# A change to a kernel

A Trainium2 kernel in raw Bass. Each change is traced through the code before it is run; then its result is given, and at the end why.

## The inputs

From the reference program:

~~~python
kernel_name = 'mk_xattn_seq_d4_seqx_r8_592f67'
~~~

The reference program's inputs, by name, type and shape:

~~~text
x: float32 [32, 64, 256]
ctx_2048: float32 [32, 64, 256]
mask_BxS2_ik0: int32 [32, 64]
mask_BxS2_bf1: bool [32, 64]
L0_xattn_ln1_scale: float32 [256]
L0_xattn_ln1_offset: float32 [256]
L0_xattn_wq1: float32 [256, 2048]
L0_xattn_bq1: float32 [2048]
L0_xattn_wk1: float32 [256, 2048]
L0_xattn_bk1: float32 [2048]
L0_xattn_wv1: float32 [256, 2048]
L0_xattn_bv1: float32 [2048]
L0_xattn_wo1: float32 [2048, 256]
L0_xattn_bo1: float32 [256]
L0_xattn_bias_k1: float32 [1, 1, 16, 128]
L0_xattn_bias_v1: float32 [1, 1, 16, 128]
L0_xattn_ln2_scale: float32 [256]
L0_xattn_ln2_offset: float32 [256]
L0_xattn_wq2: float32 [256, 2048]
L0_xattn_bq2: float32 [2048]
L0_xattn_wk2: float32 [256, 2048]
L0_xattn_bk2: float32 [2048]
L0_xattn_wv2: float32 [256, 2048]
L0_xattn_bv2: float32 [2048]
L0_xattn_wo2: float32 [2048, 256]
L0_xattn_bo2: float32 [256]
L0_xattn_bias_k2: float32 [1, 1, 16, 128]
L0_xattn_bias_v2: float32 [1, 1, 16, 128]
L0_xattn_ln_mlp_scale: float32 [256]
L0_xattn_ln_mlp_offset: float32 [256]
L0_xattn_w_fc1: float32 [256, 1024]
L0_xattn_b_fc1: float32 [1024]
L0_xattn_w_fc2: float32 [1024, 256]
L0_xattn_b_fc2: float32 [256]
L1_xattn_q_w: float32 [256, 256]
L1_xattn_q_b: float32 [256]
L1_xattn_kv_w: float32 [256, 512]
L1_xattn_kv_b: float32 [512]
L1_xattn_out_w: float32 [256, 256]
L1_xattn_out_b: float32 [256]
L1_xattn_postnorm_w: float32 [256]
L1_xattn_mlp_w1: float32 [256, 1024]
L1_xattn_mlp_b1: float32 [1024]
L1_xattn_mlp_w2: float32 [1024, 256]
L1_xattn_mlp_b2: float32 [256]
L2_xattn_ln1_w: float32 [256]
L2_xattn_ln1_b: float32 [256]
L2_xattn_q_w: float32 [256, 256]
L2_xattn_q_b: float32 [256]
L2_xattn_k_w: float32 [256, 256]
L2_xattn_k_b: float32 [256]
L2_xattn_v_w: float32 [256, 256]
L2_xattn_v_b: float32 [256]
L2_xattn_cproj_w: float32 [256, 256]
L2_xattn_cproj_b: float32 [256]
L2_xattn_ln2_w: float32 [256]
L2_xattn_ln2_b: float32 [256]
L2_xattn_fc_w: float32 [256, 1024]
L2_xattn_fc_b: float32 [1024]
L2_xattn_proj_w: float32 [1024, 256]
L2_xattn_proj_b: float32 [256]
L3_xattn_Wg: float32 [32, 64]
L3_xattn_bg: float32 [32]
L3_xattn_Wtheta: float32 [32, 64]
L3_xattn_btheta: float32 [32]
L3_xattn_Wphi: float32 [32, 64]
L3_xattn_bphi: float32 [32]
L3_xattn_Wz: float32 [64, 32]
L3_xattn_bz: float32 [64]
L3_xattn_gamma: float32 [64]
L3_xattn_beta: float32 [64]
~~~

## The kernel

This version passes the check below. Parts that the changes do not touch are left out, as marked.

~~~python
import math
from contextlib import ExitStack
import numpy as np
import concourse.bass as bass
from concourse import mybir
from concourse.alu_op_type import AluOpType as ALU
F32 = mybir.dt.float32
F32R = mybir.dt.float32r
I32 = mybir.dt.int32
U8 = mybir.dt.uint8
BF16 = mybir.dt.bfloat16
ACT = mybir.ActivationFunctionType
AX = mybir.AxisListType
P = 128
NB, SEQ, D = 32, 64, 256
TOK = NB * SEQ
TILES = TOK // P
KT = D // P
FF = 4 * D
FT = FF // P
CH = 512
NCH = TOK // CH
TPC = CH // P
BPC = CH // SEQ
H0, DH0 = 16, 128
H1, DH1 = 16, 16
HPT = P // DH1
NHP = H0 // 2
# ... lines 29 to 31 left out
PACK = 2048
PCOLS = PACK + 8
NPACK = 2 * NHP + 8
# ... lines 35 to 45 left out
ARENA = 12432
# ... lines 47 to 50 left out
        self.sem, self.base = sem, base
    def at(self, n):
        return n + (self.base + 1)
class Stage:
    def __init__(self, sem, ahead):
        self.sem, self.total, self.ahead = sem, ahead, ahead
# ... lines 57 to 60 left out
def build(nc, wpack, ctxT, ctx_tok, x_in, mask1, mask2, cols_in, rows_in, vb_in, out, spill):
    ctx = ExitStack()
    with ctx:
        def sb(name, cols, dt=F32):
            return ctx.enter_context(nc.sbuf_tensor(name, [P, cols], dt))
        def semaphore(name):
            return ctx.enter_context(nc.semaphore(name))
        owned = {e: [] for e in ("pe", "act", "dve", "pool")}
        def stages(owner, ahead, names):
            got = []
            for name in names.split():
                s = Stage(semaphore(name), ahead)
# ... lines 73 to 76 left out
        def cut(t, k):
            return t.rearrange("p (k n) -> p k n", k=k)
        def many(t, n):
            return t.rearrange("p (k a) -> p k a", a=1).to_broadcast([P, t.shape[1], n])
        def each(t, k):
            return t.rearrange("p (a n) -> p a n", a=1).to_broadcast([P, k, t.shape[1]])
        x_sb = cut(sb("x_sb", TILES * D)[:, :], TILES)
        ch = [sb(f"ch{i}", 2 * KT * TOK, F32R)[:, :] for i in range(2)]
        cT, hT = ([cut(t[:, s * KT * TOK:(s + 1) * KT * TOK], KT) for t in ch] for s in range(2))
        W = [[sb(f"W{b}{i}", PACK, F32R)[:, :] for i in range(2)] for b in range(2)]
        raw = sb("raw", PCOLS)
# ... lines 88 to 92 left out
        arena = sb("arena", ARENA)
        small = sb("small", 256)
        brow = sb("brow", D)[:, :]
        ps = ctx.enter_context(nc.psum_tensor("ps", [P, 8, 512], F32))
        def carve(tensor, sizes):
            at, got = 0, []
            for n in sizes:
                got.append(tensor[:, at:at + n])
# ... lines 101 to 107 left out
            return rows[:, ROWS.index(name), :]
        ident = col("ident", 0, P)
        s_cols, s_rows, s_raw, s_vb, s_hb, s_mask, s_spill, s_back, s_out = (
# ... lines 111 to 117 stand in the diff
        def settled(e):
            e.sem_inc(s_turn, 1)
        s_turn = semaphore("s_turn")
        def split3(e, dst, lhs, rhs, start, stop):
            for n, (a, b) in enumerate(((0, 0), (0, 1), (1, 0))):
                last = e.matmul(dst, lhs[a], rhs[b], start=start and n == 0, stop=stop and n == 2,
                                skip_group_check=True)
            return last
        (w_used,) = (s.phase(NPACK) for s in stages("", 0, "w_used"))
        (w_lo,) = stages("pool", 2, "w_lo")
        (v_diff,) = stages("pool", 2, "v_diff")
        w_lo, v_diff = (s.phase(NPACK) for s in (w_lo, v_diff))
# ... lines 130 to 140 stand in the diff
            if n >= NPAIR:
# ... lines 142 to 186 stand in the diff
            e.wait_ge(s_raw, n * 16)
            e.activation(W[n % 2][0][:, a], raw[:, a], ACT.Copy).then_inc(f_hi.sem, 1)
        def piece_dve(e, n, nth, k):
            a = quarter(k)
            e.wait_ge(f_hi.sem, f_hi.at(nth * F_PIECES + k))
            e.tensor_tensor(W[n % 2][1][:, a], raw[:, a], W[n % 2][0][:, a].bitcast(F32), ALU.subtract).then_inc(f_lo.sem, 1)
            if k == F_PIECES - 1:
                e.wait_ge(f_lo.sem, piece(nth, k))
                e.wait_ge(w_lo.sem, w_lo.at(n - 1))
                e.sem_inc(w_lo.sem, 1)
        def piece(nth, k):
            return f_lo.at(nth * F_PIECES + k)
        def sp_loads(e):
            x_tiles = x_in.rearrange("(t p) d -> p t d", p=P)
            ctx_cols = ctxT.rearrange("(k p) n -> p k n", p=P)
            def chunk_x(c):
                e.dma_start(x_sb[:, c * TPC:(c + 1) * TPC, :], x_tiles[:, c * TPC:(c + 1) * TPC, :]).then_inc(s_x[c], 16)
# ... lines 204 to 241 stand in the diff
            e.wait_ge(s_ctx[c], 16)
            for k in range(KT):
                e.activation(cT[0][:, k, a], ctxraw[:, k, a], ACT.Copy).then_inc(c_hi.sem, 1)
        def context_dve(e, c):
            a = slice(c * CH, (c + 1) * CH)
            for k in range(KT):
                e.wait_ge(c_hi.sem, c_hi.at(c * KT + k))
                e.tensor_tensor(cT[1][:, k, a], ctxraw[:, k, a], cT[0][:, k, a].bitcast(F32), ALU.subtract).then_inc(c_lo.sem, 1)
        N = dict(zip("st ag var sq r1 r2 r3 r4 x lo".split(),
# ... lines 251 to 266 left out
        class Parts:
            def __init__(self, pe, act, dve, pool):
                self.pe, self.act, self.dve, self.pool = pe, act, dve, pool
        class Norm:
# ... lines 271 to 282 left out
            def split(self, e, c, l=0):
                e.wait_ge(self.s["lo"].sem, self.s["lo"].at(l * (NCH * KT) + c * KT + (KT - 1)))
# ... lines 285 to 372 left out
            def act_x(self, e, c, half):
# ... lines 374 to 380 left out
                for j in (2 * half, 2 * half + 1):
# ... lines 382 to 384 left out
                    else:
                        ins = e.activation(xn[:, j, :], xt, ACT.Identity, scale=rstd[:, j:j + 1],
                                           bias=nmean[:, j:j + 1] if kind == "layer" else col("rms", KT))
# ... lines 388 to 409 left out
                    e.wait_ge(self.s["hi"].sem, self.s["hi"].at((l * NCH + c) * KT + k))
                    e.tensor_tensor(hT[1][:, k, bass.ds(c * CH, CH)], tn[:, k, :],
                                                      hT[0][:, k, bass.ds(c * CH, CH)].bitcast(F32), ALU.subtract).then_inc(self.s["lo"].sem, 1)
# ... lines 413 to 441 left out
            def act_part(self, e, c, banks, part, l=0):
                s, g, k = self.s, l * NCH + c, part % KT
                if part < KT:
                    e.wait_ge(s["T"].sem, s["T"].at(g * KT + k))
                    e.wait_ge(s["lo"].sem, s["lo"].at(g * KT - 1))
                    settled(e)
                    e.activation(tn[:, k, :], ps[:, banks[k], :], ACT.Identity,
                                              bias=self.affine(l, KT + k), scale=self.affine(l, k)).then_inc(s["ev"].sem, 1)
                else:
                    e.wait_ge(s["ev"].sem, s["ev"].at(g * KT + k))
                    e.activation(hT[0][:, k, bass.ds(c * CH, CH)], tn[:, k, :], ACT.Copy).then_inc(s["hi"].sem, 1)
# ... lines 453 to 457 left out
        qs, ks, vs, sm, pts = got[0:2], *([cut(g, k) for g in got[a:b]] for a, b, k in ((2, 4, BPC), (4, 6, TPC), (6, 7, TPC), (7, 9, TPC)))
# ... lines 459 to 467 left out
        a_k, a_q, a_V, a_S, a_T, a_O, a_wo = (
            semaphore("a_" + s) for s in "keys queries values scores probsT heads out".split())
        a_ke, a_qe, a_exp, a_pt, a_oh = (
            semaphore("a_" + s) for s in "keys_copied queries_copied exp probs_copied heads_hi".split())
        a_kb, a_ve, a_mx, a_sub, a_sum, a_rec, a_nrm, a_ol, a_acc = (
            semaphore("a_" + s) for s in "bias_key values_copied max sub sum recip normed heads_lo added".split())
        none_ok, first_mean, first_half = (semaphore(n) for n in ("none_ok", "first_mean", "first_half"))
        BS, BT, BO = (4, 5), 6, 6
# ... lines 476 to 483 left out
        def pack_ready(e, t, k):
            if t // NCH == 0:
                e.wait_ge(f_lo.sem, f_lo.at(k))
            else:
                e.wait_ge(w_lo.sem, w_lo.at(t // NCH))
# ... lines 489 to 496 left out
        def pe_norm(e, t, first):
            n = norm_turn(t, 1, 2)
            if n is not None and (n[0] == 0) == first:
                if first:
                    wait(e, a_ol, two(t - 1, 1))
                else:
                    e.wait_ge(a_sub, two(t, 1))
                norm0.pe(e, n[1], norm_bank(n[0]), n[0])
        def pe_scores(e, t):
# ... lines 506 to 510 left out
            for h in range(2):
                e.wait_ge(a_ke, two(t, h))
                e.wait_ge(a_qe, two(t, h))
                wait(e, a_sub, two(t - 1, h))
# ... lines 515 to 526 left out
        def pe_first_keys(e):
            w, x = W[0], [a[:, :, 0:CH] for a in cT]
            cell = lambda k, h: slice((2 + k) * D + h * DH0, (2 + k) * D + (h + 1) * DH0)
            e.wait_ge(f_hi.sem, f_hi.at(0))
# ... lines 531 to 538 left out
            pack_ready(e, 0, 0)
            for h in range(2):
                for k in range(KT):
# ... lines 542 to 566 stand in the diff
            wait(e, a_ol, two(t - 1, 1))
            n = norm_turn(t, 1, 2)
            if n is not None and n[0] == 0:
                e.wait_ge(norm0.s["ev"].sem, norm0.s["ev"].at(n[1] * KT + KT - 1))
            for n in range(TPC):
# ... lines 572 to 588 stand in the diff
        def pe_attend(e):
            e.wait_ge(none_ok, 1)
            for n in range(WARM):
                e.matmul(ps[:, 7, 0:P], none, none, start=True, stop=True)
            for t in range(-1, STEPS):
                u = t + 1
                last = u == STEPS
# ... lines 596 to 602 stand in the diff
                    continue
                if u == 0:
                    pe_first_keys(e)
                else:
                    if u % NCH == 0:
                        pack_ready(e, u, 0)
# ... lines 609 to 615 stand in the diff
                    e.wait_ge(first_half, 1)
                    norm0.pe(e, 0, BS)
                pe_norm(e, t, True)
# ... lines 619 to 633 stand in the diff
                    wait(e, a_acc, two(t - 1, h))
                    pe_project(e, u, 0, hT, 2 + h, h).then_inc(a_q, 1)
                if t >= 0:
# ... lines 637 to 639 left out
        def pe_last_out(e):
# ... lines 641 to 647 left out
        def act_probs(e, t):
            e.wait_ge(a_T, t + 1)
            src = cut(ps[:, BT, :], TPC)
            for h in range(2):
                wait(e, a_O, two(t - 1, h))
# ... lines 653 to 656 left out
        def act_heads(e, t):
            wait(e, a_wo, two(t - 1, 1))
            e.wait_ge(a_O, two(t, 1))
            for h in range(2):
                e.activation(head_split(h, 0), head_cells(h), ACT.Identity, bias=head_col(t, 3, h)).then_inc(a_oh, 1)
        def act_keys(e, u):
            if u % NCH == 0:
                bias_ready(e, u)
            for h in range(2):
                wait(e, a_S, two(u - 1, h))
                e.wait_ge(a_k, two(u, h))
                e.activation(ks[h][:, :, key_slots(h)], cut(ps[:, h, :], BPC), ACT.Identity,
                             bias=head_col(u, 1, h)).then_inc(a_ke, 1)
        def act_attend(e):
# ... lines 671 to 680 left out
            for t in range(-1, STEPS):
# ... lines 682 to 685 left out
                if t >= 0:
                    for h in range(2):
                        cells = sm[:, :, h * KEYS0:(h + 1) * KEYS0]
                        e.wait_ge(a_sub, two(t, h))
                        e.activation(cells, cells, ACT.Exp, scale=1.0 / math.sqrt(DH0)).then_inc(a_exp, 1)
                if last:
                    e.activation(spare, col("one"), ACT.Gelu)
                    e.wait_ge(a_q, two(t, 1))
# ... lines 694 to 707 left out
                    act_norm(e, t, range(KT, 2 * KT))
                for h in range(2):
                    wait(e, a_S, two(t, h))
# ... lines 711 to 725 stand in the diff
            act_heads(e, STEPS - 1)
            piece_act(e, NPAIR + 1, 2, 2)
        def act_piece(k):
            def run(e):
                if k == F_PIECES - 1:
                    pack_read(e, NPAIR - 1)
                piece_act(e, NPAIR + 1, 2, k)
            return run
        def dve_piece(k):
            return lambda e: piece_dve(e, NPAIR + 1, 2, k)
        def dve_heads(e, t, h):
            e.wait_ge(a_oh, two(t, 1))
            wait(e, a_wo, two(t - 1, 1))
            for b in range(2):
                ins = e.scalar_tensor_tensor(head_split(h, 1)[:, :, b, :], head_cells(h)[:, :, b, :], head_col(t, 3, h),
                                             head_split(h, 0)[:, :, b, :].bitcast(F32), ALU.add, ALU.subtract)
            ins.then_inc(a_ol, 1)
        def dve_shift(e, t, h):
            cells = cut(ps[:, BS[h], 0:TPC * KEYS0], TPC)
            e.wait_ge(a_S, two(t, h))
            e.tensor_reduce(amax[h], cells, axis=AX.X, op=ALU.max).then_inc(a_mx, 1)
            e.wait_ge(a_mx, two(t, h))
            wait(e, a_T, t)
            e.tensor_tensor(sm[:, :, h * KEYS0:(h + 1) * KEYS0], cells, many(amax[h], KEYS0), ALU.subtract).then_inc(a_sub, 1)
        def dve_scale(e, t):
            e.wait_ge(a_exp, two(t, 1))
            e.tensor_reduce(asum, sm.rearrange("p n (h k) -> p (n h) k", h=2), axis=AX.X, op=ALU.add).then_inc(a_sum, 1)
# ... lines 753 to 755 left out
            keys = sm[:, :, 1:1 + 2 * SEQ].rearrange("p n (h k) -> p n h k", h=2)
            inv = arec.rearrange("p (n h a) -> p n h a", h=2, a=1).to_broadcast([P, TPC, 2, SEQ])
            e.tensor_tensor(keys, keys, inv, ALU.mult).then_inc(a_nrm, 1)
        def dve_add(e, t, banks):
            l, c = t // LAYER, t % NCH
            for j in range(2):
                e.wait_ge(a_wo, two(t, j))
                if t % LAYER < NCH:
                    e.wait_ge(norm0.x_plus.sem, norm0.x_plus.at(l * NCH + c))
# ... lines 765 to 770 stand in the diff
            else:
                e.wait_ge(a_acc, two(l * LAYER - NCH + c, 1))
            norm0.dve_stats(e, c, l)
        def dve_attend(e):
# ... lines 775 to 778 left out
            first_dve(e, 0)
            norm0.dve_newton(e, 0)
# ... lines 781 to 788 stand in the diff
                last = u == STEPS
                if t >= 0:
# ... lines 791 to 803 left out
                if u % NCH == 0:
                    bias_ready(e, u)
                    wait(e, a_S, two(t, 1))
                    for h in range(2):
                        at = 0 if h == 0 else SEQ
                        ins = e.tensor_copy(ks[h][:, :, at:at + 1], each(head_col(u, 2, h), BPC))
                    ins.then_inc(a_kb, 1)
                if t >= 1:
                    dve_add(e, t - 1, (2, 3))
                lo = norm_turn(t, 1, 2)
# ... lines 814 to 834 stand in the diff
                    norm0.dve_x(e, turn[1], turn[0])
                if lo is not None and lo[0]:
                    norm0.dve_lo(e, lo[1], lo[0])
        def dve_last_heads(e):
            for h in range(2):
                dve_heads(e, STEPS - 1, h)
        def dve_last_out(e):
            piece_dve(e, NPAIR + 1, 2, 2)
            dve_add(e, STEPS - 1, BS)
        def nothing(e, t=None):
            return None
        def pool_attend(e):
# ... lines 847 to 849 left out
            e.tensor_copy(hbias[0], raw[:, PACK:PCOLS]).then_inc(hb_ok, 1)
            pair_bias(e, 0)
# ... lines 852 to 858 left out
            norm0.pool_row(e, 1, row("bo1"))
            pair_columns(e, 1)
# ... lines 861 to 872 stand in the diff
        def by_chunks(chunk):
            def run(e):
# ... lines 875 to 880 left out
        gelu, resid = arena[:, 0:2 * CH], cut(arena[:, 2 * CH:2 * CH + TILES * D], TILES)
        gelu = cut(gelu, 2)
# ... lines 883 to 887 left out
        def mlp(which, func, norm, nxt, out_row, residual, seam, front, behind):
# ... lines 889 to 897 left out
            nth = None if seam is None else next(FAST)
# ... lines 899 to 922 left out
            def result(e, c):
# ... lines 924 to 927 left out
                e.tensor_tensor(x_sb[:, tiles, :], ps[:, b:b + 2, :].rearrange("p b (t d) -> p (b t) d", d=D),
                                base[:, tiles, :], ALU.add).then_inc(s["res"].sem, 1)
# ... lines 930 to 1046 left out
        G = H1 // 2
        PW = 2 * DH1
# ... lines 1049 to 1081 left out
        def narrow(layer, norm, nxt, qb, kb, vb, out_row, mask, before, behind, then):
            own = layer == 1
            nk = 2 * SEQ if own else SEQ
            UB = 1 if own else 2
# ... lines 1086 to 1094 left out
            BT, BP, BJ = (4, 5), (6,) if own else (5, 6), (7, 5) if own else (7, 4)
            S_done, T_done, P_done, J_in, A_out, V_out, kv_done = (
                semaphore(f"h{layer}_{n}") for n in "scores probsT values filled act_out dve_out keysvalues".split())
            max_done, sub_done, exp_done, sum_done, inv_done, nrm_done, p_copied, hi_done, lo_done, x_bias, sel_done, b_split, v_zero = (
                semaphore(f"h{layer}_{n}") for n in "max sub exp sum inv nrm copied hi lo xbias sel bsplit vzero".split())
# ... lines 1100 to 1179 left out
            both = [x.rearrange("p (s k n) -> p s k n", s=2, k=KT) for x in ch]
# ... lines 1181 to 1255 left out
            def pe_scores(e, u):
# ... lines 1257 to 1265 left out
                for j in range(G // KT):
                    cells = ps[:, j, 0:KT * P].rearrange("p (k n) -> p k n", k=KT)
                    i, at = u // (NU // 4), u % (NU // 4) * UB * SEQ
                    keys = maskb[PW * j:PW * j + 4, at:at + UB * SEQ]
# ... lines 1270 to 1280 left out
            def pe_transpose(e, u):
                e.wait_ge(nrm_done, u + 1)
                wait(e, p_copied, u)
                for half in range(2):
                    use = slots.last_in(BT[half], min(u + 2, NU))
                    if use is not None:
                        e.wait_ge(*out_of(use))
                    if BT[half] in BP:
                        wait(e, lo_done, min(u, NU - 3))
                    for n in range(4):
                        ins = e.transpose(ps[:, BT[half], n * P:(n + 1) * P], t[u % 3][:, 4 * half + n, :], ident)
                ins.then_inc(T_done, 1)
            def pe_values(e, u):
                h, r = u // UH, u % UH
                e.wait_ge(p_copied, u + 1)
                wait(e, lo_done, u)
                if u == 0:
                    e.wait_ge(*out_of(("row",)))
                e.wait_ge(*out_of(("v", h, r // 2 if own else 0)))
                if not own and u == NU - 3:
                    e.wait_ge(*out_of(("out", last_outs[NU])))
                for k in range(KT):
                    for half in range(2):
                        for b in range(UB):
                            for j in range(G // KT):
                                rows_b = slice(b * nk, (b + 1) * nk)
                                ins = e.matmul(ps[j * PW:(j + 1) * PW, values_banks(u)[b], k * SEQ:(k + 1) * SEQ],
                                               v[h % 2][half][rows_b, r, k * P + j * PW:k * P + (j + 1) * PW],
                                               pt[rows_b, j * KT + k, half * SEQ:(half + 1) * SEQ],
                                               start=half == 0, stop=half == 1, skip_group_check=True)
                ins.then_inc(P_done, 1)
# ... lines 1312 to 1350 left out
            def act_use(e, use):
# ... lines 1352 to 1357 left out
                if use[0] == "q":
# ... lines 1359 to 1363 left out
                    for m in range(KT):
                        for half, part in enumerate(("even", "odd")):
                            ins = e.activation(qz[h % 2][:, m, :, half, :], cut(bank[:, m * HT:(m + 1) * HT], 4), ACT.Identity,
                                               bias=qbias[layer - 1][half][:, m:m + 1], scale=col(part))
                elif use[0] == "v":
# ... lines 1369 to 1373 left out
                    for half in range(2):
                        d = slice(half * DH1, (half + 1) * DH1)
                        src = bank.rearrange("p (m g d) -> p m g d", m=2, g=G)[:, :, :, d]
# ... lines 1377 to 1478 left out
            def dve_lo(e, w):
                _, _, cells, to = values_of(w)
# ... lines 1481 to 1495 left out
            def dve(e):
# ... lines 1497 to 1502 left out
                for u in range(NU):
# ... lines 1504 to 1511 left out
                    e.tensor_tensor(t[u % 3].rearrange("p (j k) (b n) -> p j (k b) n", k=KT, n=nk), cells, m4,
                                    ALU.subtract).then_inc(sub_done, 1)
# ... lines 1514 to 1553 left out
            def pool_split(e, i):
                n = pack + 1
                if i == 0:
                    e.wait_ge(s_raw, n * 16)
                    pack_read(e, n - 2)
                    e.tensor_copy(W[n % 2][0], raw[:, 0:PACK]).then_inc(p_hi.sem, 1)
                else:
                    a = quarter(i - 1)
                    e.wait_ge(p_hi.sem, p_hi.at(nth_pool))
                    ins = e.tensor_tensor(W[n % 2][1][:, a], raw[:, a], W[n % 2][0][:, a].bitcast(F32), ALU.subtract)
                    if i == F_PIECES:
                        ins.then_inc(w_lo.sem, 1)
            def pool_keys(e, h, i):
                if i == 0:
# ... lines 1568 to 1574 stand in the diff
                                        x[i][:, :, h * HT:(h + 1) * HT].bitcast(F32).rearrange("p k (u n) -> p k u n", n=SEQ))
                if i == 1:
                    ins.then_inc(kv_done, 1)
# ... lines 1578 to 1622 left out
        mlp0, mlp0_start, mlp0_part = mlp(0, ACT.Gelu, norm0, norm1, "b_fc2", None, 2 * NHP + 2, next0, tail0)
# ... lines 1624 to 1626 left out
        mlp1, mlp1_start, mlp1_part = mlp(1, ACT.Gelu_apprx_tanh, rms1, norm2, "mlp_b2", resid, 2 * NHP + 5, next1, tail1)
        norm2m = Norm("layer", 1e-5, static_affine("l2m"), row=row("proj_b"))
        load_mask2, narrow2_part = narrow(2, norm2, norm2m, "l2q", "l2k", "l2v", "cproj_b", mask2, mlp1["res"], tail1, next2)
        mlp2, mlp2_start, mlp2_part = mlp(2, ACT.Gelu_apprx_tanh, norm2m, None, None, None, None, next2, tail2)
        def fetch_residual(e):
            e.dma_start(resid, spill.rearrange("(t p) d -> p t d", p=P)).then_inc(s_back, 16)
        next0.lead = mlp0_start
        next0.after = {0: Parts(pe_last_values, act_last_probs, nothing, None), 1: Parts(nothing, act_piece(1), dve_piece(1), None),
                       2: Parts(pe_last_out, act_last_heads, dve_last_heads, None), 3: Parts(nothing, nothing, dve_last_out, None),
                       4: Parts(nothing, act_piece(3), dve_piece(3), None)}
        next1.lead, next1.after_act = mlp1_start, fetch_residual
        next2.lead, next2.after_act = mlp2_start, nothing
        (F_done, pj_done, wm_done, gx_done, zT_done, Y_done, z_exp, fT_ok, wm_ok, z_min, tp_ok, gx_ok, z_rec, wy_ok, z_st, z_nrm, z_last,
         z_c, z_early, z_sum, z_pow, z_mean, z_w, z_o) = (semaphore(f"z_{n}") for n in
            "F columns merged g probsT Y exp fT mergedout min thetaphi gx rec wbias stats norm normlast consts early summary pow mean scaled out".split())
        s_ct = [semaphore(f"s_ct{b}") for b in range(2)]
        NCX = 8
        got = carve(arena, [8 * D] + [D] * NCX + [D] * 4 + [D] * 4 + [4 * D] * 2 + [P + 1] + [TILES * D])
        fT, cx, th, ph = carve(got[0], [4 * D] * 2), got[1:1 + NCX], got[1 + NCX:3 + NCX], got[3 + NCX:5 + NCX]
        got = got[5 + NCX:]
        gx = [cut(g, 2) for g in got[0:4]]
        ff = [cut(g, 4) for g in got[4:6]]
# ... lines 1649 to 1663 left out
        def sp_context(e):
            e.wait_ge(mlp2["res"].sem, mlp2["res"].at(0))
            for t in range(TILES):
                wait(e, pj_done, (t - NCX) // 2 + 1)
# ... lines 1668 to 1675 left out
        def dve_merge(e):
            e.wait_ge(wm_done, 1)
            e.tensor_copy(merged, ps[:, BM, 0:P])
            e.tensor_tensor(zbias, ps[:, BM, P:P + 1], col("bz"), ALU.add).then_inc(wm_ok, 1)
        def pe_columns(e, p):
# ... lines 1681 to 1684 left out
            wait(e, tp_ok, p)
# ... lines 1686 to 1755 left out
        def act_tiles(e):
            for t in range(TILES + 1):
# ... lines 1758 to 1761 left out
                if t < TILES:
# ... lines 1763 to 1765 left out
                    for a in range(2):
                        e.wait_ge(z_min, 2 * t + a + 1)
                        for q in (2 * a, 2 * a + 1):
                            ins = e.activation(ff[b][:, q, :], halves(t, a)[:, q % 2, :], ACT.Exp, scale=-1.0,
                                               bias=zneg[b][:, q:q + 1], accum_out=zsum[b][:, q:q + 1])
# ... lines 1771 to 1888 left out
        def begin(e, name):
            for stage in owned[name]:
                e.sem_inc(stage.sem, stage.ahead)
# ... lines 1892 to 1940 left out
def kernel(**inputs):
    import concourse.bacc as bacc
    from concourse.bass_utils import run_bass_kernel_spmd
    v = {k: np.asarray(a) for k, a in inputs.items()}
    f0, f1, f2, f3 = (f"L{i}_xattn_" for i in range(4))
    def rows_on_partitions(w):
# ... lines 1947 to 1961 stand in the diff
    packs += [[quarters(v[f0 + "w_fc1"]), zero8], [rows_on_partitions(v[f0 + "w_fc2"]), zero8],
              [*(rows_on_partitions(w) for w in (v[f1 + "q_w"], kv[:, :, 0], kv[:, :, 1], v[f1 + "out_w"])), zero8],
# ... lines 1964 to 1971 stand in the diff
        block = np.concatenate(blocks, axis=1)
        consts[:block.shape[0], COLS[name][0]:COLS[name][0] + block.shape[1]] = block
    one, nil = np.ones(D, np.float32), np.zeros(D, np.float32)
# ... lines 1975 to 2022 left out
~~~

## The check

Each version is built for the chip and then run in the instruction-level simulator with its race detector on. The run must end, and the outputs must be finite and agree with the reference within bounds. A version can fail by a data race, a semaphore race, a deadlock, NaN or inf, wrong values, a read of memory that it has not written, or a refusal by the build. The simulator fills memory that was never written with NaN and refuses most reads of bytes that still belong to an earlier tile. The race detector takes semaphore waits and drains, with what follows from them, as order. Queue order serves between TensorE's matmuls and transposes, except in the row-tile case below; on another engine it does not order a compute instruction's write after an earlier compute instruction's read, whatever the distance. It also counts as data races, when nothing orders them, two engines on one PSUM bank and 32-partition quadrant, reads included; two matmuls from different row tiles of one tiling mode into one bank and quadrant; and two Pool instructions in which different Q7 cores both read or both write the same 16 partitions, the cores being counted from each operand's start partition. A wait on an engine's compute instruction covers its earlier compute instructions. Most reads of SBUF or PSUM bytes last written under another tensor's name are refused, padding included.

## Change 1, to the kernel above

~~~diff
--- before.py
+++ after.py
@@ -111,7 +111,7 @@
             semaphore("s_" + s) for s in "cols rows raw vb hb mask spill back out".split())
         s_x = [semaphore(f"s_x{c}") for c in range(NCH)]
         s_ctx = [semaphore(f"s_ctx{c}") for c in range(NCH)]
-        s_first = [semaphore(f"s_first{k}") for k in range(4)]
+        s_first = [semaphore(f"s_first{k}") for k in range(5)]
         def wait(e, sem, n):
             if n > 0:
                 e.wait_ge(sem, n)
@@ -130,11 +130,12 @@
         NPAIR = 2 * NHP
         hb_ok = semaphore("hb_ok")
         F_PIECES = 4
-        FIRST = (1, 2, 0, 3)
+        FIRST = (1, 3, None, 0, 2)
         (p_hi,) = (s.phase(NPACK) for s in stages("", 0, "p_hi"))
         f_hi, f_lo = (s.phase(NPACK * F_PIECES) for s in stages("", 0, "f_hi f_lo"))
-        vraw = arena[:, ARENA - 4 * D:ARENA - 2 * D]
-        vdiff = [arena[:, ARENA - (2 - b) * D:ARENA - (1 - b) * D] for b in range(2)]
+        vraw = arena[:, ARENA - 6 * D:ARENA - 2 * D]
+        vdiff = arena[:, ARENA - 2 * D:ARENA]
+        v_high, v_half = semaphore("v_high"), semaphore("v_half")
         def two(t, h):
             return 2 * t + h + 1
         def pack_read(e, n):
@@ -142,45 +143,72 @@
                 e.wait_ge(w_used.sem, w_used.at(n - NPAIR))
             elif n >= 0:
                 e.wait_ge(a_wo, two(n * NCH + NCH - 1, 1))
-        def pair_bias(e, n):
-            e.wait_ge(s_vb, n * 16 + 16)
+        def pair_bias(e, m):
+            e.wait_ge(s_vb, m * 16 + 16)
+            wait(e, a_ve, m * 16)
+            src = vraw.rearrange("p (h b d) -> p h b d", h=2, b=2)
+            e.tensor_tensor(cut(vdiff, 2), src[:, :, 0, :], src[:, :, 1, :], ALU.subtract).then_inc(v_diff.sem, 1)
+        def pair_columns(e, n):
+            if n % 2 == 0:
+                pair_bias(e, n // 2)
+            e.wait_ge(s_raw, n * 16)
             pack_read(e, n - 2)
-            e.tensor_tensor(vdiff[n % 2], vraw[:, 0:D], vraw[:, D:2 * D], ALU.subtract).then_inc(v_diff.sem, 1)
-        def pair_columns(e, n):
-            pair_bias(e, n)
-            e.wait_ge(s_raw, n * 16)
             e.tensor_copy(hbias[n % 2], raw[:, PACK:PCOLS]).then_inc(hb_ok, 1)
         def split_pool(e, n, nth):
-            b = n % 2
+            b, some = n % 2, F_PIECES - n % 2
             if n < NPAIR:
                 pair_columns(e, n)
             e.wait_ge(s_raw, n * 16)
             pack_read(e, n - 2)
-            e.tensor_copy(W[b][0], raw[:, 0:PACK]).then_inc(p_hi.sem, 1)
+            wide = slice(0, some * PACK // F_PIECES)
+            e.tensor_copy(W[b][0][:, wide], raw[:, wide]).then_inc(p_hi.sem, 1)
             e.wait_ge(p_hi.sem, p_hi.at(nth))
-            for k in range(F_PIECES):
+            for k in range(some):
                 a = quarter(k)
                 ins = e.tensor_tensor(W[b][1][:, a], raw[:, a], W[b][0][:, a].bitcast(F32), ALU.subtract)
             ins.then_inc(w_lo.sem, 1)
+        def split_half(e, n):
+            a = quarter(F_PIECES - 1)
+            e.wait_ge(s_raw, n * 16)
+            e.wait_ge(a_V, n // 2 * 16 + 16)
+            e.tensor_copy(W[1][0][:, a], raw[:, a]).then_inc(v_high, 1)
+            e.wait_ge(v_high, n // 2 + 1)
+            e.tensor_tensor(W[1][1][:, a], raw[:, a], W[1][0][:, a].bitcast(F32), ALU.subtract).then_inc(v_half, 1)
         def quarter(k):
             return slice(k * PACK // F_PIECES, (k + 1) * PACK // F_PIECES)
+        def first_place(i):
+            if FIRST[i] is None:
+                return raw_ahead, [w[:, quarter(F_PIECES - 1)] for w in W[1]]
+            return raw[:, quarter(FIRST[i])], [w[:, quarter(FIRST[i])] for w in W[0]]
         def first_act(e, i):
-            a = quarter(FIRST[i])
+            src, (hi, _) = first_place(i)
             e.wait_ge(s_first[i], 16)
             if i:
                 e.wait_ge(f_hi.sem, f_hi.at(i - 1))
-            e.activation(W[0][0][:, a], raw[:, a], ACT.Copy).then_inc(f_hi.sem, 1)
+            e.activation(hi, src, ACT.Copy).then_inc(f_hi.sem, 1)
         def first_dve_hi(e, i):
-            a = quarter(FIRST[i])
+            src, (hi, _) = first_place(i)
             e.wait_ge(s_first[i], 16)
             e.wait_ge(f_hi.sem, f_hi.at(i - 1))
-            e.tensor_copy(W[0][0][:, a], raw[:, a]).then_inc(f_hi.sem, 1)
+            e.tensor_copy(hi, src).then_inc(f_hi.sem, 1)
         def first_dve(e, i):
-            a = quarter(FIRST[i])
+            src, (hi, lo) = first_place(i)
             e.wait_ge(f_hi.sem, f_hi.at(i))
-            e.tensor_tensor(W[0][1][:, a], raw[:, a], W[0][0][:, a].bitcast(F32), ALU.subtract).then_inc(f_lo.sem, 1)
-            if i == F_PIECES - 1:
+            e.tensor_tensor(lo, src, hi.bitcast(F32), ALU.subtract).then_inc(f_lo.sem, 1)
+            if i == len(FIRST) - 1:
                 e.wait_ge(f_lo.sem, f_lo.at(i))
+                e.sem_inc(w_lo.sem, 1)
+        def second_act(e, k):
+            a = quarter(k)
+            e.wait_ge(s_raw, 16)
+            e.activation(W[1][0][:, a], raw[:, a], ACT.Copy).then_inc(f_hi.sem, 1)
+        def second_dve(e, k):
+            a = quarter(k)
+            e.wait_ge(f_hi.sem, f_hi.at(len(FIRST) + k))
+            e.tensor_tensor(W[1][1][:, a], raw[:, a], W[1][0][:, a].bitcast(F32), ALU.subtract).then_inc(f_lo.sem, 1)
+            if k == F_PIECES - 2:
+                e.wait_ge(f_lo.sem, f_lo.at(len(FIRST) + k))
+                e.wait_ge(w_lo.sem, w_lo.at(0))
                 e.sem_inc(w_lo.sem, 1)
         def piece_act(e, n, nth, k):
             a = quarter(k)
@@ -204,38 +232,41 @@
             def chunk_ctx(c):
                 e.dma_start(ctxraw[:, :, c * CH:(c + 1) * CH], ctx_cols[:, :, c * CH:(c + 1) * CH]).then_inc(s_ctx[c], 16)
             def first(i):
-                e.dma_start(raw[:, quarter(FIRST[i])], wpack[0, :, quarter(FIRST[i])]).then_inc(s_first[i], 16)
+                src = wpack[NPACK, :, quarter(F_PIECES - 1)] if FIRST[i] is None else wpack[0, :, quarter(FIRST[i])]
+                e.dma_start(first_place(i)[0], src).then_inc(s_first[i], 16)
             chunk_x(0)
             chunk_ctx(0)
             first(0)
             e.dma_start(raw[:, PACK:PCOLS], wpack[0, :, PACK:PCOLS]).then_inc(s_hb, 16)
             first(1)
+            first(2)
             e.dma_start(cols[:, :], cols_in[:, :]).then_inc(s_cols, 16)
             e.dma_start(vraw, vb_in[0, :].partition_broadcast(P)).then_inc(s_vb, 16)
-            first(2)
+            first(3)
             chunk_x(1)
             chunk_ctx(1)
-            first(3)
+            first(4)
             for c in (2, 3):
                 chunk_x(c)
                 chunk_ctx(c)
             e.dma_start(rows.rearrange("p r d -> p (r d)"), rows_in[:].partition_broadcast(P)).then_inc(s_rows, 16)
-            for n in range(1, 3):
+            for n in range(1, NPAIR):
                 e.wait_ge(hb_ok, n)
                 e.wait_ge(w_lo.sem, w_lo.at(n - 1))
+                if n % 2 == 0:
+                    e.wait_ge(v_half, n // 2)
                 e.dma_start(raw[:, :], wpack[n, :, :]).then_inc(s_raw, 16)
-                e.wait_ge(v_diff.sem, v_diff.at(n - 1))
-                e.dma_start(vraw, vb_in[n, :].partition_broadcast(P)).then_inc(s_vb, 16)
-            with e.Fori(3, NPAIR) as n:
-                e.wait_ge(w_lo.sem, w_lo.at(n - 1))
-                e.dma_start(raw[:, :], wpack[bass.ds(n, 1), :, :].rearrange("a p n -> (a p) n")).then_inc(s_raw, 16)
-                e.wait_ge(v_diff.sem, v_diff.at(n - 1))
-                e.dma_start(vraw, vb_in[bass.ds(n, 1), :].rearrange("a d -> (a d)").partition_broadcast(P)).then_inc(s_vb, 16)
+                if n % 2:
+                    m = n // 2 + 1
+                    if m < NPAIR // 2:
+                        e.wait_ge(v_diff.sem, v_diff.at(m - 1))
+                        e.dma_start(vraw, vb_in[m, :].partition_broadcast(P)).then_inc(s_vb, 16)
             with e.Fori(NPAIR, NPACK) as n:
                 e.wait_ge(w_lo.sem, w_lo.at(n - 1))
                 e.dma_start(raw[:, :], wpack[bass.ds(n, 1), :, :].rearrange("a p n -> (a p) n")).then_inc(s_raw, 16)
         ATTEND = 2 * CH + 2 * BPC * KEYS0 + 2 * TPC * D + TPC * 2 * KEYS0 + 2 * TPC * SEQ
         ctxraw = cut(arena[:, ATTEND:ATTEND + KT * TOK], KT)
+        raw_ahead = arena[:, ATTEND + KT * TOK + P:ATTEND + KT * TOK + P + PACK // F_PIECES]
         c_hi, c_lo = (s.phase(NCH * KT) for s in stages("", 0, "c_hi c_lo"))
         def context_act(e, c):
             a = slice(c * CH, (c + 1) * CH)
@@ -542,25 +573,30 @@
                     ins = e.matmul(ps[:, h, :], w[1][:, cell(k, h)], x[0][:, k, :], start=False, stop=k == KT - 1,
                                    skip_group_check=True)
                 ins.then_inc(a_k, 1)
-        def pe_values(e, t, j):
-            c, w = t % NCH, W[t // NCH % 2]
-            for i in range(2):
-                a = (c * TPC + 2 * j + i) * P
-                for k in range(KT):
-                    ins = split3(e, ps[:, j, i * D:(i + 1) * D], [x[:, k, a:a + P] for x in cT],
-                                 [x[:, (4 + k) * D:(5 + k) * D] for x in w], i == 0 and k == 0, k == KT - 1)
+        def values_done(t, i):
+            pair, c = t // NCH, t % NCH
+            return pair // 2 * 16 + (16 if pair % 2 else c * TPC + i + 1)
+        def late_values(c, n):
+            return ctxraw[:, n // 2, c * CH + n % 2 * D:c * CH + (n % 2 + 1) * D]
+        def pe_values(e, t, i):
+            a = (t % NCH * TPC + i) * P
+            for nth, k in enumerate((1, 0)):
+                if t == 0 and i == 0:
+                    pack_ready(e, t, 1 + nth)
+                ins = split3(e, ps[:, i % 2, :], [x[:, k, a:a + P] for x in cT],
+                             [x[:, 6 * D:8 * D] for x in W[1 - k]], nth == 0, nth == 1)
             ins.then_inc(a_V, 1)
         def pe_out(e, t, banks):
             w = W[t // NCH % 2]
             if t < NCH:
-                pack_ready(e, t, 3)
+                pack_ready(e, t, 4)
             e.wait_ge(a_ol, two(t, 1))
             for j in range(2):
                 for i in range(2):
                     a = (2 * j + i) * P
                     for h in range(2):
                         ins = split3(e, ps[:, banks[j], i * D:(i + 1) * D], [x[:, a:a + P] for x in oT[h]],
-                                     [x[:, (6 + h) * D:(7 + h) * D] for x in w], i == 0 and h == 0, h == 1)
+                                     [x[:, (4 + h) * D:(5 + h) * D] for x in w], i == 0 and h == 0, h == 1)
                 ins.then_inc(a_wo, 1)
         def pe_transpose(e, t):
             e.wait_ge(a_nrm, t + 1)
@@ -572,17 +608,18 @@
                 ins = e.transpose(ps[:, BT, n * P:(n + 1) * P], sm[:, n, 1:1 + 2 * SEQ], ident)
             ins.then_inc(a_T, 1)
         def pe_heads(e, t):
-            e.wait_ge(a_ve, two(t, 1))
+            e.wait_ge(a_ve, values_done(t, TPC - 1))
             e.wait_ge(a_pt, two(t, 1))
             wait(e, a_ol, two(t - 1, 1))
             for h in range(2):
                 for n in range(TPC):
+                    values = late_values(t % NCH, n) if t // NCH % 2 else vs[t % 2][:, n, :]
                     at = (h * TPC + n) * SEQ
                     for d in range(2):
                         for b in range(2):
                             keys, dims = slice(b * SEQ, (b + 1) * SEQ), slice(d * SEQ, (d + 1) * SEQ)
                             ins = e.matmul(ps[dims, BO + b, at:at + SEQ],
-                                           vs[t % 2][keys, n, h * DH0 + d * SEQ:h * DH0 + (d + 1) * SEQ],
+                                           values[keys, h * DH0 + d * SEQ:h * DH0 + (d + 1) * SEQ],
                                            pts[h][keys, n, :], start=True, stop=True)
                 ins.then_inc(a_O, 1)
         none = arena[:, ATTEND + KT * TOK:ATTEND + KT * TOK + P]
@@ -596,7 +633,7 @@
                 if t >= 0:
                     pe_scores(e, t)
                 if last:
-                    e.wait_ge(a_ve, two(t, 1))
+                    e.wait_ge(a_ve, values_done(t, TPC - 1))
                     next0.lead(e)
                     pe_out(e, t - 1, (2, 3))
                     pe_transpose(e, t)
@@ -609,7 +646,7 @@
                     if u < NCH:
                         e.wait_ge(c_lo.sem, c_lo.at(u * KT + KT - 1))
                     for h in range(2):
-                        e.wait_ge(a_ve, two(t, h))
+                        e.wait_ge(a_ve, values_done(t, 2 + h))
                         pe_project(e, u, 2 * D, cT, h, h).then_inc(a_k, 1)
                 if t < 0:
                     e.wait_ge(s_cols, 16)
@@ -619,15 +656,21 @@
                 if t >= 1:
                     pe_out(e, t - 1, (2, 3))
                 pe_norm(e, t, False)
-                for j in range(2):
-                    if u == 0:
-                        pack_ready(e, u, 1)
-                    e.wait_ge(a_ke, two(u, j))
-                    pe_values(e, u, j)
-                    if t >= 0 and j == 0:
-                        pe_transpose(e, t)
+                if u // NCH % 2:
+                    pe_transpose(e, t)
+                else:
+                    if u % NCH == 0:
+                        wait(e, v_half, u // NCH // 2)
+                    for i in range(TPC):
+                        if i < 2:
+                            e.wait_ge(a_ke, two(u, i))
+                        else:
+                            e.wait_ge(a_ve, values_done(u, i - 2))
+                        pe_values(e, u, i)
+                        if t >= 0 and i == 0:
+                            pe_transpose(e, t)
                 if u == 0:
-                    pack_ready(e, u, 2)
+                    pack_ready(e, u, 3)
                 if u % LAYER < NCH:
                     norm0.split(e, u % NCH, u // LAYER)
                 for h in range(2):
@@ -711,15 +754,15 @@
                     e.wait_ge(a_q, two(u, h))
                     e.activation(qs[h], ps[:, 2 + h, :], ACT.Identity, bias=head_col(u, 0, h)).then_inc(a_qe, 1)
                 if t < 0:
-                    first_act(e, 3)
+                    first_act(e, 4)
                     context_act(e, 2)
                 if t >= 0:
                     act_heads(e, t)
                 if t == 0:
                     context_act(e, 3)
                 if t == 1:
-                    for k in range(F_PIECES):
-                        piece_act(e, 1, 1, k)
+                    for k in range(F_PIECES - 1):
+                        second_act(e, k)
         def act_last_probs(e):
             act_probs(e, STEPS - 1)
         def act_last_heads(e):
@@ -765,6 +808,13 @@
                 wait(e, a_acc, two(t - NCH, j))
                 xs = x_sb[:, c * TPC + 2 * j:c * TPC + 2 * j + 2, :]
                 e.tensor_tensor(xs, cut(ps[:, banks[j], :], 2), xs, ALU.add).then_inc(a_acc, 1)
+        def dve_values(e, u):
+            e.wait_ge(v_diff.sem, v_diff.at(u // NCH // 2))
+            wait(e, a_O, two(u - 2, 1))
+            for i in range(TPC):
+                e.wait_ge(a_V, values_done(u, i))
+                e.tensor_tensor(vs[u % 2][:, i, :], ps[:, i % 2, 0:D], vdiff[:, 0:D], ALU.add)
+                e.tensor_tensor(late_values(u % NCH, i), ps[:, i % 2, D:2 * D], vdiff[:, D:2 * D], ALU.add).then_inc(a_ve, 1)
         def dve_stats(e, l, c):
             if l == 0:
                 e.wait_ge(s_x[c], 16)
@@ -781,8 +831,9 @@
             e.scalar_tensor_tensor(nmean, mv[:, :, 0], -1.0, rstd, ALU.mult, ALU.mult).then_inc(first_mean, 1)
             norm0.normed(e, 0, (0, 1)).then_inc(norm0.s["x"].sem, 1)
             first_dve(e, 1)
-            first_dve_hi(e, 2)
-            first_dve(e, 2)
+            for i in (2, 3):
+                first_dve_hi(e, i)
+                first_dve(e, i)
             norm0.dve_lo(e, 0)
             for t in range(-1, STEPS):
                 u = t + 1
@@ -814,21 +865,17 @@
                 if t in (0, 1, 2):
                     norm0.dve_lo(e, lo[1], lo[0])
                 if t == 0:
-                    first_dve(e, 3)
+                    first_dve(e, 4)
                 if t == 2:
-                    for k in range(F_PIECES):
-                        piece_dve(e, 1, 1, k)
+                    for k in range(F_PIECES - 1):
+                        second_dve(e, k)
                 turn = norm_turn(t, 2, 3)
                 if turn is not None:
                     dve_stats(e, *turn)
                 if t == STEPS - 2:
                     dve_stats(e, 2, 1)
-                e.wait_ge(v_diff.sem, v_diff.at(u // NCH))
-                for j in range(2):
-                    e.wait_ge(a_V, two(u, j))
-                    wait(e, a_O, two(u - 2, 1))
-                    e.tensor_tensor(vs[u % 2][:, 2 * j:2 * j + 2, :], cut(ps[:, j, :], 2),
-                                    each(vdiff[u // NCH % 2], 2), ALU.add).then_inc(a_ve, 1)
+                if u // NCH % 2 == 0:
+                    dve_values(e, u)
                 if t < 0:
                     context_dve(e, 1)
                 if turn is not None:
@@ -861,12 +908,17 @@
             for c in (2, 3):
                 e.wait_ge(a_nrm, c + 1)
                 norm0.pool_row(e, c, row("bo1"))
+            split_half(e, 1)
             for n in range(2, NHP + 1):
                 split_pool(e, n, n - 2)
+                if n % 2:
+                    split_half(e, n)
             for c in range(NCH):
                 norm0.pool(e, c, row("bo2"), 1)
             for n in range(NHP + 1, 2 * NHP + 1):
                 split_pool(e, n, n - 2)
+                if n % 2 and n < NPAIR - 1:
+                    split_half(e, n)
             norm0.pool(e, 0, row("b_fc2"), 2)
         FAST = iter(range(3, NPACK))
         POOLED = iter(range(NPAIR - 1, NPACK))
@@ -1568,7 +1620,7 @@
                     if h:
                         e.wait_ge(*out_of(("v", h - 1, 1)))
                     else:
-                        e.wait_ge(v_diff.sem, v_diff.at(NPAIR - 1))
+                        e.wait_ge(v_diff.sem, v_diff.at(NPAIR // 2 - 1))
                     norm.split(e, h // 2)
                 for x, src in ((cT, 0), (hT, SEQ)):
                     ins = e.tensor_copy(kv[i].rearrange("p k (u n) -> p k u n", n=P)[:, :, :, src:src + SEQ],
@@ -1947,15 +1999,17 @@
         return w.reshape(-1, P, w.shape[1]).transpose(1, 0, 2).reshape(P, -1)
     def quarters(w):
         return rows_on_partitions(w).reshape(P, KT, 4, D).transpose(0, 2, 1, 3).reshape(P, -1)
-    packs, pairs = [], []
+    packs, pairs, values = [], [], []
     zero8 = np.zeros((P, 8), np.float32)
     for a in (1, 2):
         g = {n: v[f"{f0}{n}{a}"] for n in ("wq", "wk", "wv", "wo", "bq", "bk", "bv", "bias_k", "bias_v")}
         for w in range(NHP):
             c = slice(w * 2 * DH0, (w + 1) * 2 * DH0)
             bias = [g[n].reshape(-1)[c].reshape(2, DH0).T for n in ("bq", "bk", "bias_k", "bias_v")]
+            both = slice(w // 2 * 4 * DH0, (w // 2 + 1) * 4 * DH0)
             packs.append([rows_on_partitions(g["wq"][:, c]), rows_on_partitions(g["wk"][:, c]),
-                          rows_on_partitions(g["wv"][:, c]), rows_on_partitions(g["wo"][c, :]), *bias])
+                          rows_on_partitions(g["wo"][c, :]), g["wv"][P:, both], *bias])
+            values.append(g["wv"][:P, both])
             pairs.append([g["bv"][c], g["bias_v"].reshape(-1)[c]])
     kv = v[f1 + "kv_w"].reshape(D, D, 2)
     kvb = v[f1 + "kv_b"].reshape(D, 2)
@@ -1964,8 +2018,12 @@
               [quarters(v[f1 + "mlp_w1"]), zero8], [rows_on_partitions(v[f1 + "mlp_w2"]), zero8],
               [*(rows_on_partitions(v[f2 + n]) for n in ("q_w", "k_w", "v_w", "cproj_w")), zero8],
               [quarters(v[f2 + "fc_w"]), zero8], [rows_on_partitions(v[f2 + "proj_w"]), zero8]]
+    nothing = np.zeros((P, 2 * D), np.float32)
+    for n in range(1, 2 * NHP, 2):
+        packs[n][3] = values[n + 1] if n + 1 < 2 * NHP else nothing
+    packs.append([nothing] * 3 + [values[0], zero8])
     wpack = np.stack([np.concatenate(p, axis=1) for p in packs])
-    vb = np.stack([np.concatenate(p) for p in pairs])
+    vb = np.stack([np.concatenate(p) for p in pairs]).reshape(NHP, -1)
     consts = np.zeros((P, NCOL), np.float32)
     def put(name, *vectors):
         blocks = [a.reshape(-1, P).T if a.ndim == 1 else a for a in vectors]
~~~

### Trace

**Step 1. The diff, hunk by hunk.**
- `s_first` grows to 5.
- `FIRST = (1, 3, None, 0, 2)`. `vraw` is now 4D wide at arena 10896..11920, `vdiff` is one 2D buffer at 11920..12432, and `v_high`, `v_half` are new.
- `pair_bias` runs once per two pairs. `split_pool` does 3 quarters for odd packs. `split_half`, `first_place`, `second_act` and `second_dve` are new.
- SP: a fifth first load into `raw_ahead` (arena 9368..9880), an unrolled loop over packs 1..15, `vb` by two pairs.
- PE: `pe_values` fills a bank with 512 columns. `pe_out` reads `wo` at `(4 + h) * D` instead of `(6 + h) * D`. `pe_heads` may read `late_values`, which lie in `ctxraw`.
- PE loop: values only for even pairs, with `a_ve` waits inside.
- ACT: `first_act(4)`, then `second_act` for 3 quarters.
- DVE: `dve_values`, `first_dve_hi` for 2 and 3, `second_dve`.
- Pool: calls of `split_half`.
- `pool_keys`: the `v_diff` index becomes 7.
- Host: pack order is wq, wk, wo, wv half; an extra pack stands at index 24; `vb` is (8, 1024).

**Step 2. Host layout against the reads.** Each even pack n holds `g["wv"][P:, both]` in quarter 3, and odd pack n holds `values[n + 1]`, the first 128 rows for the next even pair. PE reads `W[1 - k]`: k=1 takes W[0] (rows P:), k=0 takes W[1] (rows :P). For u=0, W[1] quarter 3 comes from pack 24, which is 3·512 + 512 + 8 = 2056 columns. The pack count before the append is 16 + 8 = 24, so index `NPACK` fits. The `vb` row is bv, bias_v, bv, bias_v, matching `(h b d)`. The layouts agree.

**Step 3. First pack order.** Quarter 1 (wk) is piece 0, which `pe_first_keys` waits for. `pe_values` at t=0 waits `f_lo.at(1)` for W[0] quarter 3 and `f_lo.at(2)` for W[1] quarter 3. Queries wait for piece 3 (quarter 0) and `pe_out` for piece 4 (quarter 2). The pieces count 5 + 3 = 8, so `f_lo.at(nth * F_PIECES + k)` with nth=2 still begins at 8. The increments of `f_hi` by ACT and DVE are chained by `f_hi.at(i - 1)`. Nothing is off here.

**Step 4. Does the value ring hold?** `a_V` and `a_ve` rise by 4 per even-pair step. u=0: i=0, 1 wait `a_ke` 1, 2 on banks 0, 1; i=2 waits `a_ve` 1, i=3 waits 2. u=8: `values_done(8, 0)` = 17, following 16. u=59: pair 14, 7·16 + 12 + 4 = 128. Keys at u=4 wait `values_done(3, 2)` = 15 and 16 for banks 0 and 1. `vs[0]` at u=2 waits `a_O` two(0,1), the last read of it. `late_values` of chunk 0 is read by the heads of t=4, and u=8 waits two(6,1), past t=4. The first write into `ctxraw` chunk c comes after `a_V`, whose matmuls waited for `c_lo`, so both readers of that raw chunk are done.

**Step 5. Can the added PE waits on `a_ve` stall?** DVE reaches `dve_values(u)` after `dve_add(t - 1)` and the norm work, whose PE sources (`pe_out(t - 1)`, `pe_norm`) are issued before `pe_values`. The lines 791 to 803 are left out, but `pe_out(t - 1)` already waits `a_ol` of t-1 ahead of the values, so the heads on DVE lag by one step. No cycle shows.

**Step 6. Pool and SP.** `split_half(1)` waits `a_V` 16 and raises `v_half` to 1. Pack 2's load waits `hb_ok` 2, `w_lo.at(1)` and `v_half` 1, so `raw` quarter 3 survives until read. u=8 waits `v_half` 1; u=56 waits 7, given by n=13. n=15 skips the half, and the load of pack 16 waits only `w_lo.at(15)`, which is right since that quarter is zeros and unread. `pair_bias(1)` waits `a_ve` 16 before rewriting `vdiff`. The `vraw` reload m waits `v_diff.at(m - 1)`. These counts close.

**Step 7. Who else knows what each quarter of W holds?** Moving `wo` from quarter 3 to quarter 2 matters to any code that overwrites W by quarters. `split_pool` waits `pack_read(n - 2)` for the whole buffer. The other writer is `piece_act` and `piece_dve` for pack `NPAIR + 1` = 17, in W[17 % 2] = W[1], where pack 15 lives.

The unchanged code reads:
`if k == F_PIECES - 1: pack_read(e, NPAIR - 1)`
in `act_piece`, so only piece 3 waits for `a_wo` two(63,1). Piece 2 is issued in `act_last_heads`:
`act_heads(e, STEPS - 1)` then `piece_act(e, NPAIR + 1, 2, 2)`.

Piece 2 writes `W[1][0][:, quarter(2)]`, columns 1024..1536 = 4D..6D. Before the change those were value weights; now they are pack 15's `wo`.

**Step 8. Does anything order that write after the last `pe_out`?** `pe_out(63)` reads `x[:, (4 + h) * D:(5 + h) * D]` of W[63 // 4 % 2] = W[1], exactly those columns. The waits in `act_last_heads` ahead of the ACT write are:
- `act_heads(63)`: `a_wo` two(62,1) and `a_O` two(63,1). These cover `pe_out(62)` and the heads of 63, not `pe_out(63)`.
- `e.wait_ge(s_raw, n * 16)` = 272: the load of pack 17 followed `w_lo.at(16)`, from `split_pool(16)`, which waited `pack_read(14)`, meaning `a_wo` of step 59.

None reaches `pe_out(63)`. That call itself waits `a_ol` two(63,1), produced by DVE after `a_oh`, the very increments `act_heads(63)` makes just before the ACT write. So the ACT write and the PE read run side by side. `next0.after` puts `pe_last_out` and `act_last_heads` in the same slot 2. The body of `pe_last_out` is left out, but `dve_add(e, STEPS - 1, BS)` waits `a_wo` for step 63, which only a `pe_out` raises.

The low half has the same fault: `dve_last_out` runs `piece_dve(e, NPAIR + 1, 2, 2)` before `dve_add(63)` waits `a_wo`, writing `W[1][1]` quarter 2. Its waits are `f_hi` only. By the Trainium skill's big-picture page the engines run in parallel and meet only at semaphores, so this is unordered on every schedule.

**Step 9. Remaining places.** `pool_keys` waits `v_diff.at(7)`, the eighth and last increment. Part of what else uses arena 9368..11408 lies in lines left out. `dve_values` adds one PSUM input and one SBUF input, which is legal.

**Step 10. Weighing.** Values, weights and bias counts are consistent through step 62. The certain fault is the write-after-read on W[1] quarter 2 between pack 17's piece 2 on ACT (and on DVE for the low half) and the last output projection. It may also spoil values, as the gelu layer's weights replace `wo`, but the detector meets the unordered pair itself. The forecast is a data race.

Verdict before the run: it fails with a data race (chance of passing: 4 in 100).

### Result

The version failed with a data race.

~~~text
RaceCondition: Single-core race (core 0)
READ(W10) without proper synchronization with prior op WRITE(W10) which is Activation instruction #831, but this READ is only synchronized with Activation instructions through #830.
Prior Instruction I-2117 : ACT Activation wait:S[s_raw]>=272 out=[dt.float32r@W10_set+1024:[[2048, 128], [1, 512]]] in=[dt.float32@raw_set+1024:[[2056, 128], [1, 512]], 0, 1, 0] func=ActivationFunctionType.Copy  update:S[f_hi]++1
Current Instruction I-17867 :  PE Matmult wait:S[a_heads_lo]>=128 out=[dt.float32@ps_set+2048:[[4096, 128], [1, 256]]] in=[dt.float32r@W10_set+1024:[[2048, 128], [1, 256]], dt.float32r@split_arena_set+2048:[[4096, 128], [1, 128]]] start_tensor_calc=True stop_tensor_calc=False tile_size=(128, 128) tile_position=(0, 0) 
~~~

## Trying a fix

Step 8 found this fault. ACT's write I-2117 (`s_raw` >= 272, `W10_set+1024`, pack 17 piece 2) is unordered with PE's read I-17867 (`a_heads_lo` >= 128, `pe_out(63)`). ACT must wait for `a_wo` 128 between `act_heads` and that piece; `f_hi` then covers DVE's low half. Swapping pieces would disturb their counts.

~~~diff
--- before.py
+++ after.py
@@ -768,4 +768,5 @@
         def act_last_heads(e):
             act_heads(e, STEPS - 1)
+            pack_read(e, NPAIR - 1)
             piece_act(e, NPAIR + 1, 2, 2)
         def act_piece(k):
~~~

`pack_read(e, NPAIR - 1)` waits for `a_wo` 128, raised by the last matmul of `pe_out(63)`, so the reads of both halves of W[1] quarter 2 precede the writes. The heads that `pe_out(63)` needs are issued before the wait, so no cycle shows, unless a left-out line of `pe_last_out` waits for piece 2. A second fault could lie in left-out arena users that meet `late_values`. Both risks look small. Chance of passing: 83 in 100.

The patched version passed the check.

The run confirms that the wait orders both writes of piece 2 after the last projection and that nothing stalls; the patched version was not run on a chip. The patch cures the fault and gives up the overlap of piece 2 with that projection, with ACT's later work held behind it. Piece 3's own `pack_read(e, NPAIR - 1)` is now redundant.

## Why change 1 failed

The deciding rule, in the check and the Trainium skill's architecture overview: engines run in parallel and only semaphores order them. The old layout was safe: quarter 2 held value weights, whose last matmuls come ahead of the heads that `a_O` counts, and `wo` lay in the quarter whose piece was guarded. A chip would be harmed: weights still needed may be replaced.

The trace in hindsight. The forecast was right. Step 7 found the moved quarter and step 8 decided it by listing what ACT waits for. Step 7's "The other writer" is too narrow: `split_half` and `pool_split` also write parts of W, the first behind `a_V` and the second behind its own `pack_read(e, n - 2)`, so the omission does not change the forecast. The low-half race on `W[1][1]` that step 8 adds is real in the code, though the message does not report it; the patched version lacks it, since `piece_dve` waits on `f_hi`, now raised after the last projection. Step 8 noted that the body of `pe_last_out` is left out; the message's matmul settles it. Step 1's arena range for `raw_ahead` needs KEYS0 (those of `vraw` and `vdiff` follow from `ARENA` and `D`), and step 4's `c_lo` order for u=0 lies in `pe_first_keys`; both rest on left-out lines. The patched version's pass finds no fault there in the simulator.

To carry over. When a change moves an operand to another part of a shared weight buffer, check every piecewise overwrite of that buffer: each piece must be ordered, by a wait of its own or by one already made, after the last read of what it now covers.
